# A change to a kernel

A Trainium2 kernel in raw Bass. Each change is traced through the code before it is run; then its result is given, and at the end why.

## The inputs

From the reference program:

~~~python
kernel_name = 'mk_sandwich_d1_jaxref_r4_72d827'
_drawn_inputs = setup_inputs
def setup_inputs(seed: int=0):
    np.random.seed(seed)
    _w = jnp.asarray
    def _L0_attn_setup():
        import jax, jax.numpy as jnp
        import numpy as np
        D_MODEL = 256
        NUM_HEADS = 16
        D_H = D_MODEL // NUM_HEADS
        BATCH, SEQ = (4, 512)
        key = jax.random.key(seed)
        kx, kq, kk, kv, ko = jax.random.split(key, 5)
        sigma = (2.0 / (D_MODEL + D_MODEL)) ** 0.5
        def trunc(k):
            return jax.random.truncated_normal(k, -3.0, 3.0, (D_MODEL, D_MODEL), dtype=jnp.float32) * sigma
        return {'x': jax.random.normal(kx, (BATCH, SEQ, D_MODEL), dtype=jnp.float32), 'Wq': trunc(kq), 'Wk': trunc(kk), 'Wv': trunc(kv), 'Wo': trunc(ko)}
    _L0_attn_in = _L0_attn_setup()
    def _L0_ffn_setup():
        import jax, jax.numpy as jnp
        import numpy as np
        ALPHA = 1.702
        LIMIT = 7.0
        TOP_K = 2
        key = jax.random.key(seed)
        ks = jax.random.split(key, 4)
        B, S, H, E, I = (2, 256, 256, 8, 512)
        return {'hidden_states': jax.random.normal(ks[0], (B, S, H), jnp.float32), 'router_weight': jax.random.normal(ks[1], (E, H), jnp.float32), 'router_bias': jnp.zeros((E,), jnp.float32), 'gate_up_proj': jax.random.normal(ks[2], (E, H, 2 * I), jnp.float32) * 0.02, 'gate_up_bias': jnp.zeros((E, 2 * I), jnp.float32), 'down_proj': jax.random.normal(ks[3], (E, I, H), jnp.float32) * 0.02, 'down_bias': jnp.zeros((E, H), jnp.float32)}
    _L0_ffn_in = _L0_ffn_setup()
    _d = {'L0_attn_x': _L0_attn_in['x'], 'L0_attn_Wq': _L0_attn_in['Wq'], 'L0_attn_Wk': _L0_attn_in['Wk'], 'L0_attn_Wv': _L0_attn_in['Wv'], 'L0_attn_Wo': _L0_attn_in['Wo'], 'L0_ffn_router_weight': _L0_ffn_in['router_weight'], 'L0_ffn_router_bias': _L0_ffn_in['router_bias'], 'L0_ffn_gate_up_proj': _L0_ffn_in['gate_up_proj'], 'L0_ffn_gate_up_bias': _L0_ffn_in['gate_up_bias'], 'L0_ffn_down_proj': _L0_ffn_in['down_proj'], 'L0_ffn_down_bias': _L0_ffn_in['down_bias']}
    _x0 = _d['L0_attn_x']
    _d['L0_attn_x'] = jax.random.normal(jax.random.fold_in(jax.random.key(seed), 1), (8, 1024, 256), dtype=_x0.dtype)
    del _x0
    return _d
def setup_inputs(seed=0):
    import zlib
    import numpy as np
    out = dict(_drawn_inputs(seed))
    spreads = {'L0_ffn_router_bias': (0.0, 0.486),
     'L0_ffn_gate_up_bias': (0.0, 0.1),
     'L0_ffn_down_bias': (0.0, 0.1)}
    factors = {}
    for name, (base, spread) in spreads.items():
        noise = np.random.default_rng([zlib.crc32(name.encode()), seed]).standard_normal(out[name].shape)
        drawn = base * np.exp(spread * noise) if base else spread * noise
        out[name] = jnp.asarray(drawn.astype(out[name].dtype))
    for name, factor in factors.items():
        out[name] = (out[name] * factor).astype(out[name].dtype)
    return out
~~~

## The kernel

This version passes the check below. Parts that the changes do not touch are left out, as marked.

~~~python
from contextlib import ExitStack
import concourse.bass as bass
from concourse import mybir
ALU = mybir.AluOpType
ACT = mybir.ActivationFunctionType
AX = mybir.AxisListType
F32 = mybir.dt.float32
BF16 = mybir.dt.bfloat16
I32 = mybir.dt.int32
U32 = mybir.dt.uint32
P = 128
QUAD = 32
B, S, D = 8, 1024, 256
T = B * S
H, DH = 16, 16
KT = D // P
HALF = 512
NB = HALF // P
SB = S // P
PARTS = 3
E, I = 8, 512
TOPK = 2
# ... lines 23 to 26 left out
ROWS = 6 * DH
ROWS_M = ROWS + 2
# ... lines 29 to 33 left out
def first_stage(nc, x, wq_t, wk_t, wv_t, qk_parts, v_aug, ident):
    STORES = 4 * PARTS + 1
    with ExitStack() as ctx:
        def sb(name, shape, dt=F32):
            return ctx.enter_context(nc.sbuf_tensor(name, shape, dt))
        def sem(name):
            return ctx.enter_context(nc.semaphore(name))
# ... lines 41 to 45 left out
        pad = sb("a_pad", [P, 1])
# ... lines 47 to 49 left out
        xn_t = sb("xn_t", [P, 2, KT, HALF])
        rest = sb("rest", [P, 2, HALF])
        parts = sb("parts", [P, 2, PARTS, 4, HALF], BF16)
        vout = sb("vout", [P, 2, H, NB, 2 * DH])
        ps_t = ctx.enter_context(nc.psum_tensor("ps_t", [P, KT, HALF], F32))
        ps_m = ctx.enter_context(nc.psum_tensor("ps_m", [P, 4, HALF], F32))
# ... lines 56 to 61 left out
        v_ps, v_ready, ones = sem("v_ps"), sem("v_ready"), sem("ones")
# ... lines 63 to 66 left out
        block = ctx.enter_context(nc.Block())
        @block.sync
        def _(sp):
            for j, w in enumerate((wq_t, wk_t)):
                sp.dma_start(w_qk[:, :, j * D:(j + 1) * D], w.rearrange("(k p) n -> p k n", p=P)).then_inc(weights_in, 16)
            sp.dma_start(w_v[:], wv_t.rearrange("(k p) n -> p k n", p=P)).then_inc(weights_in, 16)
            def store(b, u):
                sp.wait_ge(part3, b * 8 + 4 * u + 4 + 2)
                for z in range(PARTS):
                    for m in range(4):
                        sp.dma_start(qk_t[b, u, z, m // 2, m % 2], parts[:, u, z, m]).then_inc(out_done[u], 16)
                sp.wait_ge(v_ready, b * 2 + u + 2)
                sp.dma_start(v_t[b, u], vout[:, u].rearrange("p h c d -> p h (c d)")).then_inc(out_done[u], 16)
            for u in range(2):
                sp.dma_start(xin[:, u], x_t[0, u]).then_inc(x_in[u], 16)
            with sp.Fori(0, B - 1) as b:
                for u in range(2):
                    sp.wait_ge(xn_ready, b * 2 + u + 1)
                    sp.dma_start(xin[:, u], x_t[b + 1, u]).then_inc(x_in[u], 16)
                    store(b, u)
            for u in range(2):
                store(B - 1, u)
            for u in range(2):
                sp.wait_ge(out_done[u], (B + 1) * STORES * 16)
        @block.vector
        def _(dve):
            dve.memset(vout[:], 1.0).then_inc(ones, 1)
            dve.sem_inc(rest1, 4)
            with dve.Fori(0, B) as b:
                for u in range(2):
                    n = b * 2 + u
                    dve.wait_ge(x_in[u], (b + 1) * 16)
                    for c in range(NB):
                        last = dve.bn_stats(stats[:, c], xin[:, u, c])
                    last.then_inc(s_stats, 1)
                    dve.wait_ge(s_stats, n + 1)
                    dve.memset(pad[:], 0.0)
                    for c in range(NB):
                        last = dve.bn_aggr(mv[:, c], stats[:, c])
                    last.then_inc(s_mv, 1)
                    dve.wait_ge(s_std, n + 1)
                    dve.reciprocal(rstd[:], std[:]).then_inc(s_rstd, 1)
                    dve.wait_ge(s_rstd, n + 1)
                    for c in range(NB):
                        last = dve.tensor_scalar(xn[:, u, c], xin[:, u, c], mv[:, c, 0:1], rstd[:, c:c + 1],
                                                 ALU.subtract, ALU.mult)
                    last.then_inc(xn_ready, 1)
                    for m in range(4):
                        k = n * 4 + m
                        dve.wait_ge(part1, k + 1)
                        dve.wait_ge(part3, k + 1)
                        dve.tensor_tensor(rest[:, m % 2], ps_m[:, m], parts[:, u, 0, m], ALU.subtract).then_inc(rest1, 1)
        @block.scalar
        def _(act):
            act.wait_ge(ones, 1)
            for u in range(2):
                act.sem_inc(out_done[u], STORES * 16)
            act.sem_inc(v_ready, 1)
            with act.Fori(0, B) as b:
                for u in range(2):
                    n = b * 2 + u
                    act.wait_ge(s_mv, n + 1)
                    act.activation(std[:], mv[:, :, 1], ACT.Sqrt, bias=EPS).then_inc(s_std, 1)
                    act.wait_ge(xt_ps, n + 1)
                    act.activation(xn_t[:, u], ps_t[:], ACT.Copy).then_inc(xt_ready, 1)
                    for m in range(4):
                        k = n * 4 + m
                        act.wait_ge(qk_ps, k + 1)
                        if m == 0:
                            act.wait_ge(out_done[u], (b + 1) * STORES * 16)
                        act.activation(parts[:, u, 0, m], ps_m[:, m], ACT.Copy).then_inc(part1, 1)
                        act.wait_ge(rest1, k + 1 + 4)
                        act.activation(parts[:, u, 1, m], rest[:, m % 2], ACT.Copy).then_inc(part2, 1)
                    act.wait_ge(v_ps, n + 1)
                    act.activation(vout[:, u, :, :, 0:DH], ps_v[:].rearrange("p c (h d) -> p h c d", d=DH),
                                   ACT.Copy).then_inc(v_ready, 1)
        @block.gpsimd
        def _(pool):
            pool.sem_inc(part3, 2)
            with pool.Fori(0, B) as b:
                for u in range(2):
                    for m in range(4):
                        k = (b * 2 + u) * 4 + m
                        pool.wait_ge(part2, k + 1)
                        pool.tensor_tensor(parts[:, u, 2, m], rest[:, m % 2], parts[:, u, 1, m],
                                           ALU.subtract).then_inc(part3, 1)
        @block.tensor
        def _(pe):
            pe.wait_ge(weights_in, 48)
            with pe.Fori(0, B) as b:
                for u in range(2):
                    n = b * 2 + u
                    pe.wait_ge(xn_ready, n + 1)
                    for k in range(KT):
                        for c in range(NB):
                            last = pe.transpose(ps_t[:, k, c * P:(c + 1) * P], xn[:, u, c, k * P:(k + 1) * P], ident)
                    last.then_inc(xt_ps, 1)
                    pe.wait_ge(xt_ready, n + 1)
                    for m in range(4):
                        pe.wait_ge(rest1, n * 4 + m + 1)
                        for k in range(KT):
                            last = pe.matmul(ps_m[:, m], w_qk[:, k, m * P:(m + 1) * P], xn_t[:, u, k],
                                             start=(k == 0), stop=(k == KT - 1))
                        last.then_inc(qk_ps, 1)
                    pe.wait_ge(v_ready, n + 1)
                    for c in range(NB):
                        for k in range(KT):
                            last = pe.matmul(ps_v[:, c], xn_t[:, u, k, c * P:(c + 1) * P], w_v[:, k],
                                             start=(k == 0), stop=(k == KT - 1))
# ... lines 176 to 188 stand in the diff
        def sem(name):
            return ctx.enter_context(nc.semaphore(name))
        qs = sb("qs", [P, SETS * 4, S], BF16)
        ks = sb("ks", [P, SETS * 4, S], BF16)
        vs = sb("vs", [P, SETS * 4, SB, 2 * DH])
        cmax = sb("cmax", [P, 2, NM])
        rmax = sb("rmax", [P, 2, SB])
        mpart = sb("mpart", [P, 2, SB], BF16)
# ... lines 197 to 208 stand in the diff
        e_scores, e_done = sem("e_scores"), sem("e_done")
        pv_done = sem("pv_done")
        o_copied = [sem(f"o_copied{k}") for k in range(2)]
# ... lines 212 to 218 stand in the diff
        block = ctx.enter_context(nc.Block())
        @block.sync
        def _(sp):
            def load(n, slot):
                at = 0
                for z, often in ((0, 3), (1, 2), (2, 1)):
                    rows = slice(at, at + often * DH)
                    sp.dma_start(qs[rows, slot], qk_parts[n, 0, z:z + 1].broadcast_to([often, DH, S])).then_inc(loads[slot], 16)
# ... lines 227 to 240 stand in the diff
                if refill:
                    for d in range(4):
# ... lines 243 to 256 stand in the diff
            for k in range(2):
                dve.sem_inc(o_copied[k], 1)
# ... lines 259 to 265 stand in the diff
                        dve.tensor_copy(mrow[:], rows_tile).then_inc(rows_sb, 1)
                    dve.wait_ge(s_scores, h * NM + c + 1)
                    dst = rmax[:, par, i:i + 1] if i < NB else cmax[:, par, c:c + 1]
                    dve.reduce_max(dst, ps_s[:, c % RS, 0:w], AX.X).then_inc(s_cmax, 1)
                    if after:
                        after(c)
                dve.wait_ge(s_cmax, (h + 1) * NM)
                dve.reduce_max(rmax[:, par, NB:SB], cmax[:, par, NB:NM].rearrange("p (i k) -> p i k", k=2), AX.X).then_inc(s_rmax, 1)
                dve.wait_ge(s_rmax, h + 1)
# ... lines 275 to 282 stand in the diff
                        dve.wait_ge(o_out, quad * 16 + 16)
                        dve.tensor_copy(ot[:, 0:HALF], ps_o[:, 0:HALF]).then_inc(o_copied[0], 1)
# ... lines 285 to 291 stand in the diff
                    dve.wait_ge(rows_ps, HEADS)
# ... lines 293 to 307 stand in the diff
            act.sem_inc(e_done, RE)
            def turn(i, u):
                quad = i * SETS + u
                for c, (j, q0, w) in enumerate(EXPC):
                    act.wait_ge(pv_done, quad * NE + c + 1)
                    for s in range(4):
                        g = c * 4 + s
                        act.wait_ge(e_scores, quad * NE * 4 + g + 1)
                        act.activation(pw[:, g % RP, 0:w], ps_e[:, g % RE, 0:w], ACT.Exp, scale=SCALE).then_inc(e_done, 1)
            with act.Fori(0, LOOP) as i:
                for u in range(SETS):
                    turn(i, u)
            for quad in range(LOOP * SETS, QUADS):
                turn(quad // SETS, quad % SETS)
        @block.tensor
        def _(pe):
            pe.sem_inc(pv_done, RP // 4)
# ... lines 325 to 343 stand in the diff
                pe.wait_ge(e_done, quad * NE * 4 + g + 1)
                masked = q0 == j * P
                last = pe.matmul(ps_e[:, g % RE, 0:w], ks[0:ROWS_M, slot, j * P:(j + 1) * P], qs[0:ROWS_M, slot, q0:q0 + w],
                                 start=True, stop=not masked)
                if masked:
                    last = pe.matmul(ps_e[:, g % RE, 0:P], ident_b, mask_kq, start=False, stop=True)
                last.then_inc(e_scores, 1)
            def weigh(quad, u, c):
                j, q0, w = EXPC[c]
                pe.wait_ge(e_done, quad * NE * 4 + c * 4 + 4 + RE)
                for s in range(4):
                    last = pe.matmul(ps_o[s * QUAD:(s + 1) * QUAD, q0:q0 + w], vs[:, u * 4 + s, j], pw[:, (c * 4 + s) % RP, 0:w],
                                     start=(j == 0), stop=(c + 1 in (first_bank, NE)))
                last.then_inc(pv_done, 1)
            def turn(i, u, heads=4, more=True):
                quad = i * SETS + u
                for c in range(NE):
                    for s in range(4):
                        d, m = divmod(c * 4 + s, NM)
                        if d < heads:
                            slot, times = head(i, u, AHEAD + d)
# ... lines 365 to 371 stand in the diff
                            exp_scores(quad, u * 4 + s, c + 1, s)
                        elif more:
                            slot, times = head(i, u, 4 + s)
                            pe.wait_ge(rows_in[slot], (times + 1) * 16)
                            exp_scores(quad + 1, slot, 0, s)
                    if c in (0, first_bank):
                        pe.wait_ge(o_copied[c // first_bank], quad + 1)
                    weigh(quad, u, c)
            for h in range(AHEAD):
                pe.wait_ge(loads[h], 7 * 16)
                for c in range(NM):
                    max_scores(h, h, c, first=(h == 0))
            for s in range(4):
                pe.wait_ge(rows_in[s], 16)
                exp_scores(0, s, 0, s)
            with pe.Fori(0, LOOP) as i:
                for u in range(SETS):
                    turn(i, u)
            for quad in range(LOOP * SETS, QUADS):
                turn(quad // SETS, quad % SETS, heads=max(0, min(4, HEADS - quad * 4 - AHEAD)), more=quad + 1 < QUADS)
class Marks:
    def __init__(self, sem, start):
        self.sem, self.start, self.n = sem, start, 0
    def on(self, instruction):
        instruction.then_inc(self.sem, 1)
        self.n += 1
    def wait(self, engine):
        engine.wait_ge(self.sem, self.start + self.n)
def output_stage(nc, x, o_t, rden, wo_t, router_t, router_bias, x1, xs, consts, kept):
    STEPS = 2 * B
    CHAIN_A, CHAIN_B = 3, 13
    slots_all, weights_all, base, table = kept
    iota_e = consts["iota_e"]
    with ExitStack() as ctx:
        def sb(name, shape, dt=F32):
            return ctx.enter_context(nc.sbuf_tensor(name, shape, dt))
        def sem(name):
            return ctx.enter_context(nc.semaphore(name))
        w_o = sb("w_o", [P, KT, D])
        w_r = sb("w_r", [P, KT, E])
        bias_r = sb("bias_r", [P, E])
        den = sb("den", [P, S])
        rd = sb("rd", [P, S])
        o_in = sb("o_in", [P, 2, KT, HALF])
        rd_in = sb("rd_in", [P, 2, KT, HALF])
        on = sb("on", [P, KT, HALF])
        xin = sb("c_xin", [P, 2, NB, D])
        y = sb("c_y", [P, NB, D])
        x1_sb = sb("x1_sb", [P, 2, NB, D])
        h = sb("c_h", [P, 2, NB, D])
        h_t = sb("h_t", [P, KT, HALF])
        stats = sb("c_stats", [P, 2, NB, 6])
        mv = sb("c_mv", [P, 2, NB, 2])
        var = sb("c_var", [P, 2, NB])
        rstd = sb("c_rstd", [P, 2, NB])
        pad = sb("c_pad", [P, 16])
        logits = sb("logits", [P, NB, E])
        top = sb("top", [P, NB, E])
        top_at = sb("top_at", [P, NB, E], U32)
        diff = sb("diff", [P, NB, E])
        ex = sb("ex", [P, NB, E])
        total = sb("total", [P, NB])
        rtotal = sb("rtotal", [P, NB])
        at_f = sb("at_f", [P, NB, TOPK])
        hot = sb("hot", [P, NB, TOPK, E])
        sel = sb("sel", [P, NB, E], BF16)
        pos = sb("pos", [P, NB, E])
        prod = sb("prod", [P, NB, TOPK, E])
        slot_f = sb("slot_f", [P, NB, TOPK])
        slot_i = sb("slot_i", [P, 2, NB * TOPK], I32)
        zeros = sb("zeros", [P, NB, D])
        zero_at = sb("zero_at", [P, E], I32)
        count = sb("count", [P, E])
        above = sb("above", [P, E, T // P])
        n_tiles = sb("n_tiles", [P, E])
        upto = sb("upto", [P, E, E])
        ends = sb("ends", [P, E])
        step = sb("step", [P, E])
        past = sb("past", [P, ENTRIES, E])
        moved = sb("moved", [P, ENTRIES, E])
# ... lines 452 to 457 left out
        ps_t = ctx.enter_context(nc.psum_tensor("c_ps_t", [P, KT, HALF], F32))
        ps_r = ctx.enter_context(nc.psum_tensor("ps_r", [P, HALF], F32))
        ps_k = ctx.enter_context(nc.psum_tensor("ps_k", [P, HALF], F32))
# ... lines 461 to 477 left out
        block = ctx.enter_context(nc.Block())
        @block.sync
        def _(sp):
# ... lines 481 to 487 left out
            def load(b, u):
                for t in range(KT):
                    sp.dma_start(o_in[:, u, t], o_v[b, u, t, 0]).then_inc(loads[u], 16)
                    sp.dma_start(rd_in[:, u, t], rd_v[b, u, t].unsqueeze(1).broadcast_to([H // KT, DH, HALF])).then_inc(loads[u], 16)
# ... lines 492 to 497 left out
            with sp.Fori(0, B - 1) as b:
# ... lines 499 to 505 left out
        @block.vector
        def _(dve):
# ... lines 508 to 520 left out
            def moments(mark, src, k):
# ... lines 522 to 525 left out
                dve.memset(pad[:, k:k + 1], 0.0)
# ... lines 527 to 534 left out
            def choose(n, mark):
                dve.wait_ge(r_ps, n + 1)
                mark.on(dve.tensor_tensor(logits[:], ps_rv, bias_r[:].unsqueeze(1).broadcast_to([P, NB, E]), ALU.add))
                mark.wait(dve)
                dve.memset(pad[:, 2:3], 0.0)
# ... lines 540 to 555 left out
                dve.tensor_tensor(sel[:], hot[:, :, 0], hot[:, :, 1], ALU.add).then_inc(sel_ready, 1)
            def place(n, u, mark):
# ... lines 558 to 565 left out
                mark.on(dve.tensor_tensor(pos[:], ps_kv, base.unsqueeze(1).broadcast_to([P, NB, E]), ALU.add))
                mark.wait(dve)
                mark.on(dve.tensor_tensor(base, base, ps_k[:, NB * E:(NB + 1) * E], ALU.add))
# ... lines 569 to 576 left out
            def turn(n, u, ahead=None, before=True):
                a, r = Marks(chain_a, n * CHAIN_A), Marks(chain_b, (n - 1) * CHAIN_B)
                dve.wait_ge(w_ps, n + 1)
                if ahead is not None:
                    normalise(n + 1, ahead, 1 - u)
                moments(a, lambda c: ps_w[:, u, c], 0)
                if before:
                    choose(n - 1, r)
                a.on(apply(n, lambda c: ps_w[:, u, c], lambda c: y[:, c], 0))
                a.wait(dve)
                dve.wait_ge(stored[u], (n - u) * 8 + 16)
                dve.tensor_tensor(x1_sb[:, u], y[:], xin[:, u], ALU.add).then_inc(x1_ready, 1)
                dve.wait_ge(x1_ready, n + 1)
                moments(a, lambda c: x1_sb[:, u, c], 1)
                if before:
                    place(n - 1, 1 - u, r)
                    assert r.n == CHAIN_B, r.n
                dve.wait_ge(h_free, n + 1)
                apply(n, lambda c: x1_sb[:, u, c], lambda c: h[:, u, c], 1).then_inc(h_ready, 1)
                assert a.n == CHAIN_A, a.n
            normalise(0, 0, 0)
            turn(0, 0, ahead=0, before=False)
            with dve.Fori(0, B - 1) as b:
                turn(b * 2 + 1, 1, ahead=b + 1)
                turn(b * 2 + 2, 0, ahead=b + 1)
            turn(STEPS - 1, 1)
# ... lines 603 to 606 left out
            dve.tensor_scalar(zero_at[:], base, consts["row"], None, ALU.add).then_inc(zero_at_ready, 1)
# ... lines 608 to 617 left out
            mark.on(dve.tensor_scalar(step[:], n_tiles[:], -float(P), float(REGION), ALU.mult, ALU.add))
# ... lines 619 to 629 left out
            mark.on(dve.tensor_tensor(table[:, 0], entry[:, 0], consts["tile_at"], ALU.add))
# ... lines 631 to 640 left out
        @block.scalar
        def _(act):
            act.preload_act_table(ACT.Exp)
            with act.Fori(0, STEPS) as n:
                act.wait_ge(t_ps, n + 1)
                act.activation(h_t[:], ps_t[:], ACT.Copy).then_inc(t_ready, 1)
                act.wait_ge(ex_in, n + 1)
                act.activation(ex[:], diff[:], ACT.Exp).then_inc(ex_ready, 1)
        @block.gpsimd
        def _(pool):
            def root(n, k):
                pool.wait_ge(mv_ready, n * 2 + k + 1)
                pool.tensor_tensor(var[:, k], mv[:, k, :, 1], consts["eps"], ALU.add).then_inc(var_ready, 1)
                pool.wait_ge(var_ready, n * 2 + k + 1)
                pool.tensor_tensor(rstd[:, k], var[:, k], consts["power"], ALU.pow).then_inc(rstd_ready, 1)
            def scatter(n, u, half):
                if half == 0:
                    pool.wait_ge(slots_ready, n + 1)
                    pool.tensor_tensor(pad[:, 4 + u:5 + u], consts["row"], consts["row"], ALU.add)
# ... lines 660 to 662 left out
            def turn(n, u, done=None, before=True):
                root(n, 0)
                if done is not None:
                    scatter(n - 2, u, 1)
                root(n, 1)
                if done is not None:
                    pool.wait_ge(scattered[u], done * NB * TOPK * 16)
                pool.sem_inc(h_free, 1)
                if before:
                    scatter(n - 1, 1 - u, 0)
            turn(0, 0, before=False)
            turn(1, 1)
            with pool.Fori(0, B - 1) as b:
                turn(b * 2 + 2, 0, done=b + 1)
                turn(b * 2 + 3, 1, done=b + 1)
# ... lines 678 to 691 left out
        @block.tensor
        def _(pe):
# ... lines 694 to 720 left out
            def turn(n, u, ahead=True, before=True):
                if ahead:
                    project(n + 1, 1 - u)
                if before:
                    rank(n - 1)
                route(n, u)
            project(0, 0)
            turn(0, 0, before=False)
            with pe.Fori(0, B - 1) as b:
                turn(b * 2 + 1, 1)
                turn(b * 2 + 2, 0)
            turn(STEPS - 1, 1, ahead=False)
            rank(STEPS - 1)
def expert_stage(nc, xs, ys, gate_up, down, gate_up_bias, down_bias, bias_parts, consts, table):
    KI = I // P
    with ExitStack() as ctx:
        def sb(name, shape, dt=F32):
            return ctx.enter_context(nc.sbuf_tensor(name, shape, dt))
        def sem(name):
            return ctx.enter_context(nc.semaphore(name))
# ... lines 741 to 760 left out
        ps_y = ctx.enter_context(nc.psum_tensor("ps_y", [P, 2, HALF], F32))
# ... lines 762 to 769 left out
        block = ctx.enter_context(nc.Block())
        @block.sync
        def _(sp):
# ... lines 773 to 791 left out
            with sp.Fori(0, TILES // 2) as i:
# ... lines 793 to 801 left out
        @block.vector
        def _(dve):
# ... lines 804 to 814 left out
            with dve.Fori(0, TILES // 2) as i:
                j = i * 2
                for u in range(2):
# ... lines 818 to 823 left out
                    dve.scalar_tensor_tensor(mid[:, u], up[:, u], 1.0, gate[:, u], ALU.add, ALU.mult).then_inc(mid_ready, 1)
# ... lines 825 to 827 left out
        @block.scalar
        def _(act):
            act.preload_act_table(ACT.Sigmoid)
            def rows(n, u):
                act.wait_ge(xt_ps, n + 1)
                act.activation(x_t[:, u], ps_x[:], ACT.Copy).then_inc(xt_ready, 1)
            rows(0, 0)
            rows(1, 1)
            with act.Fori(0, TILES // 2) as i:
                j = i * 2
                for u in range(2):
                    n = j + u
                    act.wait_ge(gate_ready, n + 1)
                    act.activation(sig[:, u], gate[:, u], ACT.Sigmoid, scale=ALPHA).then_inc(sig_ready, 1)
                    act.wait_ge(ht_ps, n + 1)
                    act.activation(h_t[:, u], ps_h[:], ACT.Copy).then_inc(ht_ready, 1)
                    rows(n + 2, u)
                    act.wait_ge(y_ps, n + 1)
                    act.wait_ge(y_out[u], i * 16 + 16)
                    act.activation(y[:, u], ps_y[:, u, 0:D], ACT.Copy).then_inc(y_ready, 1)
        @block.gpsimd
        def _(pool):
            pool.memset(b_gu[:], 0.0).then_inc(b_zero, 1)
            pool.memset(b_dn[:], 0.0).then_inc(b_zero, 1)
            pool.sem_inc(b_zero, 1)
        @block.tensor
        def _(pe):
            def gate_up_of(n, u, first=False):
                e = pe.value_load(table[0:1, 1, bass.ds(n, 1)], min_val=0, max_val=E - 1)
                if not first:
# ... lines 858 to 870 left out
            gate_up_of(0, 0, first=True)
# ... lines 872 to 875 left out
            with pe.Fori(0, TILES // 2) as i:
# ... lines 877 to 894 left out
def combine_stage(nc, ys, x1, out, consts, slots_all, weights_all):
    with ExitStack() as ctx:
        def sb(name, shape, dt=F32):
            return ctx.enter_context(nc.sbuf_tensor(name, shape, dt))
        def sem(name):
            return ctx.enter_context(nc.semaphore(name))
        CHAIN = 4
        rows = sb("rows", [P, 2, NB * TOPK, D])
        slot_i = sb("e_slot_i", [P, 2, NB * TOPK], I32)
        x1_in = sb("x1_in", [P, 2, NB, D])
        first = sb("first", [P, NB, D])
# ... lines 906 to 912 left out
        pad = sb("e_pad", [P, 4])
# ... lines 914 to 921 left out
        block = ctx.enter_context(nc.Block())
        @block.sync
        def _(sp):
            for u in range(2):
                sp.dma_start(x1_in[:, u], x1_v[0, u]).then_inc(x1_loaded[u], 16)
            def store(b, u):
                sp.wait_ge(res_ready, b * 2 + u + 1)
                sp.dma_start(out_v[b, u], res[:, u]).then_inc(out_done[u], 16)
            with sp.Fori(0, B - 1) as b:
                for u in range(2):
                    store(b, u)
                    sp.dma_start(x1_in[:, u], x1_v[b + 1, u]).then_inc(x1_loaded[u], 16)
            for u in range(2):
                store(B - 1, u)
            for u in range(2):
                sp.wait_ge(out_done[u], (B + 1) * 16)
        @block.gpsimd
        def _(pool):
            def gather(n, u):
                for k in range(NB * TOPK):
                    pool.indirect_dma_start(out=rows[:, u, k], out_offset=None, in_=ys,
                                            in_offset=bass.IndirectOffsetOnAxis(slot_i[:, u, k:k + 1], 0)).then_inc(gathered[u], 16)
            def slots(n, u, turn):
                pool.tensor_copy(slot_i[:, u], slots_all[:, bass.ds(n * NB, NB)].rearrange("p c k -> p (c k)")).then_inc(slots_now[u], 1)
            def norm_rest(n):
                pool.wait_ge(mv_ready, n + 1)
                pool.tensor_tensor(var[:], mv[:, :, 1], consts["eps"], ALU.add).then_inc(var_ready, 1)
# ... lines 949 to 954 left out
            with pool.Fori(0, B - 1) as b:
                for u in range(2):
# ... lines 957 to 960 left out
                    pool.tensor_tensor(pad[:, 2 * u:2 * u + 1], consts["row"], consts["row"], ALU.add)
# ... lines 962 to 964 left out
        @block.vector
        def _(dve):
            for u in range(2):
                dve.sem_inc(out_done[u], 16)
            with dve.Fori(0, B) as b:
                for u in range(2):
# ... lines 971 to 973 left out
                    for c in range(NB):
                        last = dve.tensor_scalar(first[:, c], rows[:, u, 2 * c], weights_all[:, bass.ds(n * NB + c, 1), 0], None, ALU.mult)
                    mark.on(last)
                    mark.wait(dve)
                    for c in range(NB):
                        last = dve.scalar_tensor_tensor(both[:, c], rows[:, u, 2 * c + 1], weights_all[:, bass.ds(n * NB + c, 1), 1],
                                                        first[:, c], ALU.mult, ALU.add)
# ... lines 981 to 986 left out
                    dve.memset(pad[:, 2 * u + 1:2 * u + 2], 0.0)
# ... lines 988 to 997 left out
                    dve.tensor_tensor(res[:, u], normed[:], x1_in[:, u], ALU.add).then_inc(res_ready, 1)
                    assert mark.n == CHAIN, mark.n
def ffn_attention_kernel(nc, x, wq_t, wk_t, wv_t, wo_t, router_t, router_bias, gate_up, gate_up_bias, down, down_bias,
# ... lines 1001 to 1003 left out
    qk_parts = scratch("qk_parts", [B * H, 2, PARTS, DH, S], BF16)
    v_aug = scratch("v_aug", [B * H, P, SB, 2 * DH])
    o_t = scratch("o_t", [B * H // 4, P, S])
    rden = scratch("rden", [B * H, S])
# ... lines 1008 to 1011 left out
    with ExitStack() as ctx:
        def sb(name, shape, dt=F32):
            return ctx.enter_context(nc.sbuf_tensor(name, shape, dt))
# ... lines 1015 to 1022 left out
        with nc.Block() as block:
            @block.sync
            def _(sp):
                sp.dma_start(c32[:], const32).then_inc(consts_in, 16)
                sp.dma_start(c16_in[:], const16).then_inc(consts_in, 16)
                sp.wait_ge(consts_in, 32)
            @block.vector
            def _(dve):
                dve.wait_ge(consts_in, 32)
                dve.tensor_copy(c16[:], c16_in[:]).then_inc(consts_in, 1)
                dve.wait_ge(consts_in, 33)
# ... lines 1034 to 1037 left out
        for n, name in enumerate(("ident_b", "ones_b", "before_b", "mask_qk", "mask_kq")):
            consts[name] = c16[:, n * P:(n + 1) * P]
        first_stage(nc, x, wq_t, wk_t, wv_t, qk_parts, v_aug, consts["ident"])
        attention_stage(nc, qk_parts, v_aug, o_t, consts["ident_b"], consts["mask_qk"], consts["mask_kq"])
# ... lines 1042 to 1046 left out
def constants():
# ... lines 1048 to 1058 left out
    after = index[None, :] > index[:, None]
    const16 = np.concatenate([np.eye(P), np.ones((P, P)), after, np.where(after, MASKED, 0), np.where(after.T, MASKED, 0)], axis=1)
    return np.ascontiguousarray(const32), const16.astype(np.float32)
def kernel(L0_attn_x, L0_attn_Wq, L0_attn_Wk, L0_attn_Wv, L0_attn_Wo, L0_ffn_router_weight, L0_ffn_router_bias,
# ... lines 1063 to 1080 left out
    args.append(nc.dram_tensor("out_x", (B, S, D), F32, kind="ExternalOutput").ap())
    ffn_attention_kernel(nc, *args)
    return run_bass_kernel_spmd(nc, [given], core_ids=[0]).results[0]["out_x"]
~~~

## The check

Each version is built for the chip and then run in the instruction-level simulator with its race detector on. The run must end, and the outputs must be finite and agree with the reference within bounds. A version can fail by a data race, a semaphore race, a deadlock, NaN or inf, wrong values, a read of memory that it has not written, or a refusal by the build. The simulator fills memory that was never written with NaN and refuses most reads of bytes that still belong to an earlier tile.

## Change 1, to the kernel above

~~~diff
--- before.py
+++ after.py
@@ -176,13 +176,14 @@
                     last.then_inc(v_ps, 1)
 def attention_stage(nc, qk_parts, v_aug, o_t, ident_b, mask_qk, mask_kq):
     HEADS, QUADS = B * H, B * H // 4
-    SETS, AHEAD = 3, 5
+    SETS, AHEAD = 3, 6
     MAXC = [(i, k0, min(HALF, (i + 1) * P - k0)) for i in range(SB) for k0 in range(0, (i + 1) * P, HALF)]
     EXPC = [(j, q0 := max(j * P, bank * HALF), (bank + 1) * HALF - q0)
             for bank in range(2) for j in range(SB) if j * P < (bank + 1) * HALF]
     NM, NE = len(MAXC), len(EXPC)
     RS, RE, RP = 3, 3, 12
     LOOP = QUADS // SETS
+    TURN_AT = RS + 1
     with ExitStack() as ctx:
         def sb(name, shape, dt=F32):
             return ctx.enter_context(nc.sbuf_tensor(name, shape, dt))
@@ -197,12 +198,13 @@
         mrow = sb("mrow", [2 * SB, P], BF16)
         pw = sb("pw", [P, RP, HALF])
         ot = sb("ot", [P, S])
+        pad = sb("b_pad", [P, 1])
         ps_s = ctx.enter_context(nc.psum_tensor("ps_s", [P, RS, HALF], F32))
         ps_e = ctx.enter_context(nc.psum_tensor("ps_e", [P, RE, HALF], F32))
         ps_o = ctx.enter_context(nc.psum_tensor("ps_o", [P, S], F32))
         loads = [sem(f"loads{s}") for s in range(SETS * 4)]
         rows_in = [sem(f"rows_in{s}") for s in range(SETS * 4)]
-        ones = sem("b_ones")
+        ones, pad_set = sem("b_ones"), sem("b_pad_set")
         s_scores, s_cmax = sem("s_scores"), sem("s_cmax")
         s_rmax, s_mhi, s_mlo = sem("s_rmax"), sem("s_mhi"), sem("s_mlo")
         rows_ps, rows_sb = sem("rows_ps"), sem("rows_sb")
@@ -212,7 +214,7 @@
         o_out = sem("o_out")
         rows_tile = ps_s[0:2 * SB, RS - 1, 0:P // 2].bitcast(BF16)
         first_bank = sum(q0 < HALF for j, q0, w in EXPC)
-        first_out = 6
+        first_out, second_out = 6, 2
         def head(i, u, d):
             far = u * 4 + d
             return far % (SETS * 4), i + far // (SETS * 4)
@@ -227,14 +229,8 @@
                     sp.dma_start(ks[rows, slot], qk_parts[n, 1, 0:often]).then_inc(loads[slot], 16)
                     at += often * DH
                 sp.dma_start(vs[:, slot], v_aug[n]).then_inc(loads[slot], 16)
-            def rows(n, slot):
-                sp.wait_ge(rows_sb, n + 1)
-                sp.dma_start(qs[ROWS:ROWS_M, slot], mrow[:]).then_inc(rows_in[slot], 16)
-            def turn(i, u, refill=True, more=True):
+            def turn(i, u, refill=True):
                 quad = i * SETS + u
-                if more:
-                    for d in range(4, 8):
-                        rows(quad * 4 + d, head(i, u, d)[0])
                 for k in range(2):
                     sp.wait_ge(o_copied[k], quad + 2)
                 sp.dma_start(o_t[quad], ot[:]).then_inc(o_out, 16)
@@ -243,14 +239,25 @@
                         load((quad + SETS) * 4 + d, u * 4 + d)
             for n in range(SETS * 4):
                 load(n, n)
-            for n in range(4):
-                rows(n, n)
             with sp.Fori(0, LOOP - 1) as i:
                 for u in range(SETS):
                     turn(i, u)
             for quad in range((LOOP - 1) * SETS, QUADS):
-                turn(quad // SETS, quad % SETS, refill=quad + SETS < QUADS, more=quad + 1 < QUADS)
+                turn(quad // SETS, quad % SETS, refill=quad + SETS < QUADS)
             sp.wait_ge(o_out, (QUADS + 1) * 16)
+        @block.gpsimd
+        def _(pool):
+            def rows(n, slot):
+                pool.wait_ge(rows_sb, n + 1)
+                pool.tensor_tensor(pad[:], pad[:], pad[:], ALU.add)
+                pool.dma_start(qs[ROWS:ROWS_M, slot], mrow[:]).then_inc(rows_in[slot], 16)
+            pool.memset(pad[:], 0.0).then_inc(pad_set, 1)
+            pool.wait_ge(pad_set, 1)
+            with pool.Fori(0, LOOP) as i:
+                for d in range(SETS * 4):
+                    rows(i * SETS * 4 + d, d)
+            for n in range(LOOP * SETS * 4, HEADS):
+                rows(n, n % (SETS * 4))
         @block.vector
         def _(dve):
             dve.memset(ks[ROWS:ROWS_M], -1.0).then_inc(ones, 1)
@@ -259,7 +266,7 @@
             dve.sem_inc(o_out, 16)
             def maxima(h, par, rows=True, left=None, after=None):
                 for c, (i, k0, w) in enumerate(MAXC):
-                    if c == 2 and rows:
+                    if c == TURN_AT and rows:
                         dve.wait_ge(rows_ps, h)
                         if left is not None:
                             dve.wait_ge(*left)
@@ -275,8 +282,16 @@
                 dve.tensor_copy(mpart[:, 0], rmax[:, par]).then_inc(s_mhi, 1)
                 dve.wait_ge(s_mhi, h + 1)
                 dve.tensor_tensor(mpart[:, 1], rmax[:, par], mpart[:, 0], ALU.subtract).then_inc(s_mlo, 1)
-            def turn(i, u, heads=4):
+            def second_bank_out(quad):
+                dve.wait_ge(pv_done, (quad + 1) * NE + RP // 4)
+                dve.tensor_copy(ot[:, HALF:S], ps_o[:, HALF:S]).then_inc(o_copied[1], 1)
+            def turn(i, u, heads=4, first=False):
                 quad = i * SETS + u
+                if heads < 1:
+                    second_bank_out(quad - 1)
+                def last_quad_out(c):
+                    if c == second_out and not first:
+                        second_bank_out(quad - 1)
                 def first_bank_out(c=first_out):
                     if c == first_out:
                         dve.wait_ge(pv_done, quad * NE + first_bank + RP // 4)
@@ -285,7 +300,7 @@
                 for d in range(AHEAD, AHEAD + heads):
                     slot, times = head(i, u, d - 2)
                     maxima(quad * 4 + d, d % 2, left=(rows_in[slot], (times + 1) * 16),
-                           after=first_bank_out if d == AHEAD + 1 else None)
+                           after={AHEAD: last_quad_out, AHEAD + 1: first_bank_out}.get(d))
                 if heads < 2:
                     first_bank_out()
                 if 0 < heads < 4:
@@ -293,15 +308,15 @@
                     slot, times = head(i, u, AHEAD + heads - 2)
                     dve.wait_ge(rows_in[slot], (times + 1) * 16)
                     dve.tensor_copy(mrow[:], rows_tile).then_inc(rows_sb, 1)
-                dve.wait_ge(pv_done, (quad + 1) * NE + RP // 4)
-                dve.tensor_copy(ot[:, HALF:S], ps_o[:, HALF:S]).then_inc(o_copied[1], 1)
             for h in range(AHEAD):
                 maxima(h, h % 2, rows=(h > 0), left=(rows_in[h - 2], 16) if h >= 2 else None)
-            with dve.Fori(0, LOOP) as i:
-                for u in range(SETS):
+            turn(0, 0, first=True)
+            with dve.Fori(0, LOOP - 1) as i:
+                for u in range(1, SETS + 1):
                     turn(i, u)
-            for quad in range(LOOP * SETS, QUADS):
+            for quad in range((LOOP - 1) * SETS + 1, QUADS):
                 turn(quad // SETS, quad % SETS, heads=max(0, min(4, HEADS - quad * 4 - AHEAD)))
+            second_bank_out(QUADS - 1)
         @block.scalar
         def _(act):
             act.preload_act_table(ACT.Exp)
@@ -325,19 +340,20 @@
             pe.wait_ge(ones, 1)
             def max_scores(h, slot, c, first=False):
                 i, k0, w = MAXC[c]
-                if c == 2 and not first:
-                    pe.wait_ge(s_mlo, h)
-                    pe.wait_ge(s_cmax, h * NM)
-                    pe.transpose(rows_tile, mpart[:].rearrange("p z i -> p (z i)"), ident_b).then_inc(rows_ps, 1)
+                if not (first and c < RS):
+                    pe.wait_ge(s_cmax, h * NM + c - RS + 1)
+                if c == TURN_AT + 1 and not first:
                     pe.wait_ge(rows_sb, h)
-                elif not (first and c < RS):
-                    pe.wait_ge(s_cmax, h * NM + c - RS + 1)
                 masked = k0 + w == (i + 1) * P
                 last = pe.matmul(ps_s[:, c % RS, 0:w], qs[0:ROWS, slot, i * P:(i + 1) * P], ks[0:ROWS, slot, k0:k0 + w],
                                  start=True, stop=not masked)
                 if masked:
                     last = pe.matmul(ps_s[:, c % RS, w - P:w], ident_b, mask_qk, start=False, stop=True)
                 last.then_inc(s_scores, 1)
+                if c == TURN_AT and not first:
+                    pe.wait_ge(s_mlo, h)
+                    pe.wait_ge(s_cmax, h * NM + RS)
+                    pe.transpose(rows_tile, mpart[:].rearrange("p z i -> p (z i)"), ident_b).then_inc(rows_ps, 1)
             def exp_scores(quad, slot, c, s):
                 j, q0, w = EXPC[c]
                 g = c * 4 + s
@@ -365,7 +381,7 @@
                             if m == 0:
                                 pe.wait_ge(loads[slot], (times + 1) * 7 * 16)
                             max_scores(quad * 4 + AHEAD + d, slot, m)
-                        elif d == heads and m == 2 and 0 < heads < 4:
+                        elif d == heads and m == TURN_AT and 0 < heads < 4:
                             pe.wait_ge(s_mlo, HEADS)
                             pe.transpose(rows_tile, mpart[:].rearrange("p z i -> p (z i)"), ident_b).then_inc(rows_ps, 1)
                         if c + 1 < NE:
~~~

### Trace

1. Hunks in order.
   - `AHEAD` goes 5 to 6, and `TURN_AT = RS + 1` = 4 is new.
   - New `pad` [P,1] and semaphore `pad_set`.
   - `second_out` = 2 is new.
   - SP loses `rows` and `more`.
   - Pool gains `rows`: a wait on `rows_sb`, an add on `pad`, and the DMA `mrow` to `qs[96:98, slot]` raising `rows_in[slot]`.
   - DVE copies `rows_tile` at c == 4, and moves the second-bank copy of `ps_o` into the next quad's turn. Its loop is peeled: quad 0, quads 1 to 27, then 28 to 31.
   - PE transposes after chunk 4 instead of before chunk 2, and waits `rows_sb` at chunk 5. The tail transpose sits at m == 4.

2. Constants. MAXC has 4 + 8 = 12 entries, so NM = 12. EXPC has 4 + 8 = 12, so NE = 12 and first_bank = 4. QUADS = 32 and LOOP = 10. `pv_done` starts at 3.

3. Does the transpose clash in PSUM bank 2? `rows_tile` is in `ps_s[..., RS - 1, ...]`, the bank of chunks 2, 5, 8 and 11. In head h, PE writes chunk 3 (bank 0) and chunk 4 (bank 1), then waits `s_cmax` >= 12h+3, so the reduces of chunks 0, 1 and 2 are complete. DVE may then be reading bank 0 or 1 only. DVE reaches c = 4, waits `rows_ps` >= h, copies bank 2, then reduces chunk 4. PE writes chunk 5 only after `pe.wait_ge(rows_sb, h)`. No bank is shared at once.

4. Can those waits lock? The transpose needs `s_mlo` >= h, raised at the end of head h-1, and three reduces of head h. DVE performs both before its c = 4 wait. Chunk 4 itself needs 12h+2, also earlier. Head 0 skips both sides (`rows=(h > 0)`, `first`). For h = 1, the first transpose makes `rows_ps` 1. Closed. `mpart` is rewritten only at the end of head h, after DVE's `rows_ps` wait, so the transpose has read it.

5. Is `mrow` overwritten under the Pool DMA? Head h's copy carries row n = h-1 and waits on `rows_in` for head h-2. At h = 6: head(0,0,4) gives slot 4, value 16. At quad 3, d = 9, h = 21: head(0,3,7) gives far = 19, slot 7, times 1, value 32, and head 19's DMA is slot 7's second. Closed by `left`.

6. Does the Pool DMA overwrite `qs` rows still being read? Row n replaces head n-12. For n = 4q+8 the old head is 4q-4, in quad q-1. `rows_sb` n+1 follows PE's transpose in head 4q+9, issued in turn q, after all of quad q-1's exp matmuls. PSUM writes of TensorE land in issue order and matmuls complete in program order, so the chain PE, DVE, Pool covers it. SP's refill touches rows 0 to 95, apart from 96:98.

7. Do the rows arrive before use? The prologue runs heads 0 to 5, publishing rows 0 to 4; `exp_scores(0, s, 0, s)` needs rows 0 to 3. Turn q runs heads 4q+6 to 4q+9 and publishes rows 4q+5 to 4q+8. Its late exp needs 4q+4 to 4q+7. Enough.
   Pool's counts are 10 × 12 = 120, then 120 to 127: all 128 rows.

8. Refill with the larger AHEAD: in turn q, d = 2 and 3 touch quad q+2, loaded into quad q-1's slots once `o_copied[k]` >= q+1. With the initial 1, the second-bank copy of q-1 gives q+1. DVE now does it after chunk 2 of head 4q+6, which is d = 0. PE reaches d = 2 later, and SP has no rows work to block on. Can DVE stall there? It waits `pv_done` >= 12q+3, reached by the last weigh of turn q-1, already ahead in PE order. That weigh needs rows up to 4q+3, published by head 4q+4 in turn q-1. No cycle.

9. Second bank of `ps_o`: PE at c = 4 of quad q waits `o_copied[1]` >= q+1, so the copy of q-1 precedes the overwrite. While DVE reads that bank, PE weighs only c = 0 to 3 in the first bank. The first-bank copy comes at head 4q+7, chunk 6, index 18; the weigh of c = 3 follows index 15 in PE order, so it is reachable. `ot`: `dve.wait_ge(o_out, quad * 16 + 16)` requires the DMA of q-1 finished. That DMA needs the second copy of q-1, which now comes before in d = 0. Good.

10. Tail. PE runs quads 0 to 29 with four heads, the last being 125. Quad 30 has 128-120-6 = 2 heads; quad 31 has max(0, -2) = 0. DVE quads 28 and 29 have 4, quad 30 has 2, quad 31 has 0.
    In quad 30, PE's tail branch is d == 2, m == 4, index 28; it waits `s_mlo` 128, which follows chunk 11's reduce in bank 2. DVE waits `rows_ps` 128 and `rows_in` for head 126, then publishes row 127. PE needs it at c = 11. In quad 31, `heads < 1` copies the second bank of quad 30, then `first_bank_out()` runs, and `second_bank_out(QUADS - 1)` closes. Each quad is copied once: quad 0 has `first=True`, and turn q handles q-1. SP's last wait (31+2 = 33) equals 1 + 32.

11. Peeled indices: `for u in range(1, SETS + 1)` with u = 3 gives quad 3i+3, and `head` carries the overflow into `i + far // 12`. Parity `d % 2` equals that of 4·quad+d.

12. Pool operands: `pad` and `mrow` are in SBUF, which Pool may use; the DMA is a plain bf16 copy without cast, legal from Pool. `pad` is set by memset with a `pad_set` wait before the first read.
    Does the add race with itself? `pool.tensor_tensor(pad[:], pad[:], pad[:], ALU.add)` in row n reads what row n-1's add wrote. `rows_sb` n+1 proves only that DMA n-2 landed, so no semaphore orders adds n-1 and n. The GPSIMD reference in the Trainium skill says a core begins the next instruction after finishing its own share; the hazard is reading partitions another core wrote. Here every core reads its own partitions, and a DMA stands between. On the engine this is ordered. The value stays 0 + 0 = 0, and nothing consumes it. Whether the detector asks for a semaphore here is not shown, so this stays the weak spot.

13. Semaphore races: `rows_in[slot]` rises 16 per 12 heads, and the previous waits by DVE and PE precede the next DMA through `rows_sb`. The last rows are awaited by PE in quad 31's exp, so no DMA outlives the block unobserved.

14. Weighing: banks, counts, refills and the tail all close. The riskiest new access is the Pool DMA into `qs[96:98, slot]` from `mrow`, closed by `pool.wait_ge(rows_sb, n + 1)` and DVE's `left`. The residual doubt is the unguarded in-place add on `pad`, which would be reported as a data race if at all. The forecast is a pass.

Verdict before the run: it passes the check (chance of passing: 76 in 100).

### Result

The version failed with a data race.

~~~text
RaceCondition: Single-core race (core 0)
READ(b_pad) without proper synchronization with prior op WRITE(b_pad) which is Pool instruction #78, but this READ is only synchronized with Pool instructions through #77.
Prior Instruction I-1217 :  PL TensorTensor wait:S[rows_sb]>=R[Pool_tmp_1214] out=[dt.float32@b_pad_set:[[1, 128], [1, 1]]] in=[dt.float32@b_pad_set:[[1, 128], [1, 1]], dt.float32@b_pad_set:[[1, 128], [1, 1]]] op=AluOpType.add 
Current Instruction I-1222 :  PL TensorTensor wait:S[rows_sb]>=R[Pool_tmp_1219] out=[dt.float32@b_pad_set:[[1, 128], [1, 1]]] in=[dt.float32@b_pad_set:[[1, 128], [1, 1]], dt.float32@b_pad_set:[[1, 128], [1, 1]]] op=AluOpType.add 
~~~

## Trying a fix

Step 12 named this fault as its residual doubt: I-1222 reads `b_pad`, written by I-1217, Pool #78, but is synchronized only through #77; both wait only on `rows_sb`. Each add needs a completion increment on `pad_set`, awaited before the next add and, placed here, before the DMA.

~~~diff
--- before.py
+++ after.py
@@ -250,5 +250,6 @@
             def rows(n, slot):
                 pool.wait_ge(rows_sb, n + 1)
-                pool.tensor_tensor(pad[:], pad[:], pad[:], ALU.add)
+                pool.tensor_tensor(pad[:], pad[:], pad[:], ALU.add).then_inc(pad_set, 1)
+                pool.wait_ge(pad_set, n + 2)
                 pool.dma_start(qs[ROWS:ROWS_M, slot], mrow[:]).then_inc(rows_in[slot], 16)
             pool.memset(pad[:], 0.0).then_inc(pad_set, 1)
~~~

The memset raises `pad_set` to 1 and row n's add to n + 2, so each wait counts every earlier add, and row 127 ends at 129. No increment can precede the previous wait, and the awaited add depends only on `rows_sb`, so no new cycle arises. The remaining risk is a second fault behind the first, in the moved transpose, the Pool DMA or the peeled tail; the recount finds none, so a pass is likely. Chance of passing: 85 in 100.

The patched version passed the check.

The run bears out the fault and patch (the patched version was not run on a chip). Waiting on `pad_set` at `n + 2` cures the race. Placed before the DMA, it adds more order than needed: the DMA does not touch `pad`, yet its issue now waits for the add. By the code, a wait for `n + 1` just before row n's add would order the adds too. No printed line shows another place to mend.

## Why change 1 failed

The race report sets the rule: a Pool read needs proper synchronization with the earlier Pool write. Before the change, SP issued these row DMAs, without a `pad`.

On a chip the output would not be harmed (not run). Every add covers the same 128 partitions from the same start, so each core meets only its own bytes. The memset is waited for, every value is 0, and nothing else reads `pad`.

The trace in hindsight. Step 12 found the exact pair and wrote that "no semaphore orders adds n-1 and n", then set against it "On the engine this is ordered" and left it as the weak spot. It took the GPSIMD page's warning about bytes another core wrote as licence for the same-core case. Even where that holds on the chip, the check is of recorded ordering, not of values. The code showed it: the add has no `then_inc`, while the memset beside it has both increment and wait. In `output_stage`, `root` waits on `var_ready` between a Pool add and the Pool `ALU.pow` instruction that reads its result, and the pad add there reads `consts["row"]`, not its own output.

Step 12 also miscounts. The copy that publishes row n is in head n+1, and its `left` waits for row n-1, so `rows_sb` n+1 proves DMA n-1 landed, not n-2. That still does not order the adds. Step 14 named this place as the doubt but ranked a pass above it; the patched version changes that place alone and passes.

To carry over. When a Pool compute instruction reads bytes that an earlier Pool instruction wrote, a previous run of itself included, find the wait or the explicit drain that covers that write: a drain of Pool between the two, or a wait on the write's own increment, or on one that comes only after the write has completed. A wait on another engine that never waited for that write, or harmless data, does not satisfy the race detector.
